# A change to a kernel

A Trainium2 kernel in raw Bass. Each change is traced through the code before it is run; then its result is given, and at the end why.

## The inputs

From the reference program:

~~~python
kernel_name = 'mk_xattn_ffn_d2_seqx_r8_838e70'
~~~

The reference program's inputs, by name, type and shape:

~~~text
x: float32 [128, 64, 128]
ctx_1024: float32 [128, 64, 128]
L0_xattn_igate_w: float32 [8, 384]
L0_xattn_igate_b: float32 [8]
L0_xattn_fgate_w: float32 [8, 384]
L0_xattn_fgate_b: float32 [8]
L0_xattn_ln_scale: float32 [128]
L0_ffn_router_w: float32 [8, 128]
L0_ffn_experts_bias: float32 [8]
L0_ffn_w1: float32 [8, 128, 256]
L0_ffn_w3: float32 [8, 128, 256]
L0_ffn_w2: float32 [8, 256, 128]
L0_ffn_sw1: float32 [1, 128, 256]
L0_ffn_sw3: float32 [1, 128, 256]
L0_ffn_sw2: float32 [1, 256, 128]
L1_xattn_Wq: float32 [128, 128]
L1_xattn_bq: float32 [128]
L1_xattn_Wk: float32 [128, 128]
L1_xattn_bk: float32 [128]
L1_xattn_Wv: float32 [128, 128]
L1_xattn_bv: float32 [128]
L1_xattn_Wp: float32 [128, 128]
L1_xattn_bp: float32 [128]
L1_ffn_w1: float32 [8, 128, 352]
L1_ffn_w3: float32 [8, 128, 352]
L1_ffn_w2: float32 [8, 352, 128]
~~~

## The kernel

This version passes the check below. Parts that the changes do not touch are left out, as marked.

~~~python
from contextlib import ExitStack
import numpy as np
import concourse.bass as bass
from concourse import mybir
F32 = mybir.dt.float32
BF16 = mybir.dt.bfloat16
F16 = mybir.dt.float16
U32 = mybir.dt.uint32
ACT = mybir.ActivationFunctionType
ALU = mybir.AluOpType
AX = mybir.AxisListType
B, S, D = 128, 64, 128
TOKENS = B * S
P = 128
TILES = 4
GROUP = TILES * P
GB = GROUP // S
GROUPS = TOKENS // GROUP
# ... lines 19 to 41 left out
ONE = 1
SLOT_TILES = 2 * TOKENS // GROUP + E0 - 1
REGION = TOKENS + GROUP
SLOT_ROWS = E0 * REGION + GROUP
E1, FF1 = 8, 352
C1 = S // E1
CHUNKS1 = [(c * P, min(P, FF1 - c * P)) for c in range((FF1 + P - 1) // P)]
class Steps:
    def __init__(self, eng, sem):
        self.eng, self.sem, self.base, self.n = eng, sem, 0, 0
# ... lines 52 to 57 left out
class Semaphores:
    def __init__(self):
        self.rooms, self.named = {}, {}
    def clear(self, sp, phase):
        for sem in self.named[phase]:
# ... lines 63 to 65 left out
class Room:
    def __init__(self, nc, ctx, sems, phase):
        self.nc, self.ctx, self.phase, self.all_sems, self.from_zero = nc, ctx, phase, [], []
        self.sems = sems.rooms.setdefault(phase, ExitStack())
        sems.named[phase] = self.all_sems
    def sb(self, name, shape, dt=F32):
        return self.ctx.enter_context(self.nc.sbuf_tensor(f"{self.phase}_{name}", shape, dt))
    def ps(self, name, shape):
        return self.ctx.enter_context(self.nc.psum_tensor(f"{self.phase}_{name}", shape, F32))
    def sem(self, name):
        self.all_sems.append(self.sems.enter_context(self.nc.semaphore(f"{self.phase}_{name}")))
        return self.all_sems[-1]
    def pool_dma_sem(self, name):
        sem = self.sem(name)
        self.from_zero.append(sem)
        return sem
    def start_at_one(self, sp):
        for sem in self.all_sems:
            if sem not in self.from_zero:
                sp.sem_inc(sem, ONE)
    def sem2(self, name):
        return [self.sem(f"{name}{k}") for k in range(2)]
def apart(eng):
    eng.nop(nofuse=True)
class SplitWeights:
    def __init__(self, nc, ctx, sems):
# ... lines 92 to 100 left out
        self.ident = r.sb("ident", [P, P])
        self.loaded, self.step = r.sem("loaded"), r.sem("step")
# ... lines 103 to 106 left out
    def load(self, sp, a):
        self.room.start_at_one(sp)
        sp.dma_start(self.ident[:, :], a["ident"]).then_inc(self.loaded, 16)
        for w, name in enumerate(self.names):
            sp.dma_start(self.raw[w][:, :], a[name].rearrange("d e f -> d (e f)")).then_inc(self.loaded, 16)
    def prepare_vector(self, v, ps):
        step = Steps(v, self.step)
# ... lines 114 to 130 left out
        step(v.scalar_tensor_tensor(out=self.y_unscale[:, :], in0=self.square[:, :], scalar=bound, in1=self.all[:, 3:4],
                                    op0=ALU.mult, op1=ALU.mult))
# ... lines 133 to 154 left out
    def up(self, pe, ps, w, cols, x_hi, x_lo):
        pe.matmul(ps, self.hi[w][:, cols], x_hi, start=True, stop=False)
        pe.matmul(ps, self.hi[w][:, cols], x_lo, start=False, stop=False)
        return pe.matmul(ps, self.lo[w][:, cols], x_hi, start=False, stop=True)
    def down(self, pe, ps, chunk, h_hi, h_lo, first, last):
        cols = slice(chunk * D, (chunk + 1) * D)
        pe.matmul(ps, h_hi, self.hi[2][:, cols], start=first, stop=False)
        pe.matmul(ps, h_hi, self.lo[2][:, cols], start=False, stop=False)
        return pe.matmul(ps, h_lo, self.hi[2][:, cols], start=False, stop=last)
class HeadBuffers:
    def __init__(self, nc, ctx, sems):
        r = self.room = Room(nc, ctx, sems, "heads")
        self.vheads = [r.sb(f"vheads{k}", [P, GB, HP1, 2, VW1]) for k in range(3)]
# ... lines 168 to 183 left out
class LayerNorm:
    def __init__(self, r):
        self.sums = [r.sb(f"sums{k}", [P, TILES, 6]) for k in range(2)]
        self.mv = [r.sb(f"mv{k}", [P, TILES, 2]) for k in range(2)]
        self.rstd = [r.sb(f"rstd{k}", [P, TILES]) for k in range(2)]
        self.shifted = [r.sb(f"shifted{k}", [P, TILES]) for k in range(2)]
        self.power = r.sb("power", [P, TILES])
        self.shifted_done, self.sums_done = r.sem("shifted_done"), r.sem("sums_done")
        self.var_done, self.rstd_done = r.sem("var_done"), r.sem("rstd_done")
    def statistics(self, v, n, k, x):
        for t in range(TILES):
            ins = v.bn_stats(self.sums[k][:, t, :], x[:, t, :])
        ins.then_inc(self.sums_done, 1)
        v.wait_ge(self.sums_done, ONE + n + 1)
        apart(v)
        for t in range(TILES):
            ins = v.bn_aggr(self.mv[k][:, t, :], self.sums[k][:, t, :])
        ins.then_inc(self.var_done, 1)
    def apply(self, v, n, k, x, y):
        v.wait_ge(self.rstd_done, ONE + n + 1)
        for t in range(TILES):
            ins = v.tensor_scalar(y[:, t, :], x[:, t, :], self.mv[k][:, t, 0:1], self.rstd[k][:, t:t + 1],
                                  ALU.subtract, ALU.mult)
        return ins
    def power_const(self, pool):
        pool.memset(self.power[:, :], -0.5).then_inc(self.shifted_done, 1)
    def root(self, pool, n, k):
        pool.wait_ge(self.var_done, ONE + n + 1)
        pool.wait_ge(self.rstd_done, ONE + n)
        apart(pool)
        pool.tensor_scalar(self.shifted[k][:, :], self.mv[k][:, :, 1], LN_EPS, None, ALU.add).then_inc(self.shifted_done, 1)
        pool.wait_ge(self.shifted_done, ONE + n + 2)
        pool.tensor_tensor(self.rstd[k][:, :], self.shifted[k][:, :], self.power[:, :], ALU.pow).then_inc(self.rstd_done, 1)
    def roots(self, pool, groups):
        self.power_const(pool)
        with pool.Fori(0, groups // 2) as j:
            for k in range(2):
                self.root(pool, 2 * j + k, k)
# ... lines 222 to 225 left out
def over_groups(eng, step, n=GROUPS):
# ... lines 227 to 231 left out
def ahead(j, q, n):
    return (j, q + n) if q + n < 4 else (j + 1, q + n - 4)
def before_it(j, q):
    return (j, q - 1) if q else (j - 1, 3)
def over_fours(eng, step, n=GROUPS):
    step(0, 0, True, 3)
    with eng.Fori(0, n // 4 - 1) as j:
        for q in range(1, 4):
            step(j, q, False, 3)
        step(j + 1, 0, False, 3)
    for q in range(1, 4):
        step(n // 4 - 1, q, False, 3 - q)
def whole(t):
    return t[(slice(None),) * len(t.shape)]
def tiles_of(dram, g):
    return dram[bass.ds(g * GROUP, GROUP), :].rearrange("(t p) d -> p t d", p=P)
def phase_gates(nc, sems, a, s):
    with ExitStack() as ctx:
        r = Room(nc, ctx, sems, "gates")
        ident = r.sb("ident", [P, P])
# ... lines 252 to 255 left out
        xn = [r.sb(f"xn{k}", [P, TILES, D]) for k in range(2)]
        xnT = [r.sb(f"xnT{k}", [D, GROUP]) for k in range(2)]
        rows = [r.sb(f"rows{k}", [2 * H0, GROUP]) for k in range(2)]
        ln = LayerNorm(r)
        psT = [r.ps(f"psT{k}", [P, GROUP]) for k in range(2)]
        psG = [r.ps(f"psG{k}", [P, GROUP]) for k in range(2)]
        const_in = r.sem("const_in")
        x_in, ctx_in = [r.sem(f"x_in{q}") for q in range(4)], r.sem2("ctx_in")
        xn_done, turned, summed = r.sem2("xn_done"), r.sem2("turned"), r.sem2("summed")
# ... lines 265 to 278 left out
            def step(j, q, first, left):
                if left >= 3:
                    if not first:
                        bj, bq = before_it(j, q)
                        sp.wait_ge(xn_done[bq % 2], ONE + 2 * bj + bq // 2 + 1)
                        apart(sp)
                    load_x(*ahead(j, q, 3))
                if left >= 1:
                    load_ctx(*ahead(j, q, 1))
# ... lines 288 to 295 left out
        def _(v):
            def statistics(j, q):
                v.wait_ge(x_in[q], ONE + 16 * j + 16)
                ln.statistics(v, 4 * j + q, q % 2, x[q])
            def step(j, q, first, left):
                k = q % 2
                if left >= 1:
                    statistics(*ahead(j, q, 1))
                v.wait_ge(turned[k], ONE + 2 * j + q // 2)
                ln.apply(v, 4 * j + q, k, x[q], xn[k]).then_inc(xn_done[k], 1)
# ... lines 306 to 310 left out
        def _(pe):
            def turn(j, k):
                pe.wait_ge(xn_done[k], ONE + j + 1)
                pe.wait_ge(copied[k], ONE + 2 * j)
                for t in range(TILES):
                    ins = pe.transpose(psT[k][:, t * P:(t + 1) * P], xn[k][:, t, :], ident[:, :])
                ins.then_inc(turned[k], 1)
            def step(j, k, first, last):
                pe.wait_ge(ctx_in[k], ONE + 16 * j + 16)
                pe.wait_ge(copied[k], ONE + 2 * j)
                pe.matmul(psG[k][0:2 * H0, :], wkv[:, :], ctxT[k][:, :], start=True, stop=False)
                if not last:
                    turn(*following(j, k))
                pe.wait_ge(copied[k], ONE + 2 * j + 1)
                pe.matmul(psG[k][0:2 * H0, :], wq[:, :], xnT[k][:, :], start=False, stop=True).then_inc(summed[k], 1)
# ... lines 326 to 329 left out
        def _(act):
            def xnT_out(j, k):
                act.wait_ge(xnT_stored[k], ONE + 16 * j)
                act.wait_ge(turned[k], ONE + j + 1)
                act.activation(xnT[k][:, :], psT[k][:, :], ACT.Copy).then_inc(copied[k], 1)
                act.wait_ge(copied[k], ONE + 2 * j + 1)
                act.dma_start(s["xnT"][:, bass.ds((2 * j + k) * GROUP, GROUP)], xnT[k][:, :]).then_inc(xnT_stored[k], 16)
# ... lines 337 to 354 left out
def phase_decay(nc, sems, a, s, split, heads):
    N = H0 * S
    with ExitStack() as ctx:
        r = Room(nc, ctx, sems, "decay")
        ident = r.sb("ident", [P, P])
# ... lines 360 to 370 left out
        turned, floor_done = r.sem("turned"), r.sem("floor_done")
        parts_done, stored = r.sem("parts_done"), r.sem("stored")
# ... lines 373 to 398 left out
        def _(v):
# ... lines 400 to 411 left out
            for whole, parts in ((neg_peak, m_parts), (am, a_parts)):
                left = whole
                for n in range(NSPLIT):
# ... lines 415 to 418 left out
                    else:
                        step(ins)
                        step(v.tensor_tensor(rest[:, :], left[:, :], parts[:, n, :], ALU.subtract))
                        left = rest
# ... lines 423 to 439 left out
def phase_mlstm(nc, sems, a, s, split, heads, res):
    N = H0 * S
    with ExitStack() as ctx:
# ... lines 443 to 455 left out
        ln = LayerNorm(r)
# ... lines 457 to 459 left out
        const_in = r.sem("const_in")
# ... lines 461 to 465 left out
        h_done, tail_done = r.sem2("h_done"), r.sem2("tail")
# ... lines 467 to 470 left out
        def _(sp):
# ... lines 472 to 478 left out
            def load(j, k, fresh=False):
# ... lines 480 to 502 left out
            def step(j, k, first, last):
                if not last:
                    load(*following(j, k), first)
# ... lines 506 to 560 left out
        def _(v):
# ... lines 562 to 575 left out
            def normalise(j, k):
# ... lines 577 to 618 left out
class Routing:
    def __init__(self, nc, ctx):
        self.x = ctx.enter_context(nc.sbuf_tensor("res_x", [P, GROUPS * TILES, D], F32))
        self.row = ctx.enter_context(nc.sbuf_tensor("res_row", [P, GROUPS * TILES, 2], U32))
        self.slot = ctx.enter_context(nc.sbuf_tensor("res_slot", [P, GROUPS * TILES, 2], U32))
        self.cw = ctx.enter_context(nc.sbuf_tensor("res_cw", [P, GROUPS * TILES, 2], F32))
def phase_moe(nc, sems, a, s, sw, res):
    T4 = TILES * E0
    UNITS = GROUPS + SLOT_TILES
    NB = 5
    with ExitStack() as ctx:
        r = Room(nc, ctx, sems, "moe")
        ident = r.sb("ident", [P, P])
# ... lines 632 to 635 left out
        xn = [r.sb(f"xn{k}", [P, TILES, D]) for k in range(4)]
        xnT = [r.sb(f"xnT{k}", [D, GROUP]) for k in range(2)]
        x_hi = [r.sb(f"x_hi{k}", [D, GROUP], F16) for k in range(2)]
        x_lo = [r.sb(f"x_lo{k}", [D, GROUP], F16) for k in range(2)]
        ln = LayerNorm(r)
# ... lines 641 to 644 left out
        either = [r.sb(f"either{k}", [P, TILES, E0], BF16) for k in range(2)]
# ... lines 646 to 657 left out
        act_g = [r.sb(f"act_g{c}", [P, GROUP]) for c in range(CH0)]
# ... lines 659 to 664 left out
        psT, psR, psK = r.ps("psT", [P, GROUP]), r.ps("psR", [P, 512]), r.ps("psK", [P, 512])
        psG = [r.ps(f"psG{c}", [P, GROUP]) for c in range(CH0)]
        psU = [r.ps(f"psU{c}", [P, GROUP]) for c in range(CH0)]
        psY = r.ps("psY", [P, TILES, D])
        const_in, w_stored = r.sem("const_in"), r.sem("w_stored")
        blank_done, tails_done, tails_in = r.sem("blank"), r.sem("tails"), r.sem("tails_in")
        xn_done, turned, x_hi_done, x_lo_done = r.sem("xn"), r.sem("turned"), r.sem("x_hi"), r.sem("x_lo")
        routed, either_done, counted, placed = r.sem("routed"), r.sem("either"), r.sem("counted"), r.sem("placed")
        scattered = [r.pool_dma_sem(f"scattered{q}") for q in range(4)]
        up_done, silu_done, h_done = r.sem("up"), r.sem("silu"), r.sem2("h")
        hi_done, lo_done, y_done, added = r.sem2("hi"), r.sem2("lo"), r.sem("y"), r.sem("added")
        front_step, gap_done, tanh_done, map_done = r.sem("front_step"), r.sem("gap"), r.sem("tanh"), r.sem("map")
        w_in, xs_in = [r.sem(f"w_in{k}") for k in range(NB)], [r.sem(f"xs_in{k}") for k in range(NB)]
# ... lines 678 to 685 left out
        def _(sp):
# ... lines 687 to 704 left out
            def load(j):
# ... lines 706 to 716 left out
            def store(j):
                sp.wait_ge(added, ONE + GROUPS + j + 1)
                sp.dma_start(s["ys"][j * GROUP:(j + 1) * GROUP, :].rearrange("(p t) d -> p t d", p=P),
                             y[j % 3][:, :, :]).then_inc(y_out[j % 3], 16)
# ... lines 721 to 729 left out
        def _(pool):
            def scatter(g):
                pool.wait_ge(placed, ONE + g + 1)
                for t in range(TILES):
                    for n in range(2):
                        at = res.row[:, g * TILES + t, n:n + 1]
                        pool.indirect_dma_start(out=s["xs"], out_offset=bass.IndirectOffsetOnAxis(ap=at, axis=0),
                                                in_=xn[g % 4][:, t, :], in_offset=None).then_inc(scattered[g % 4], 16)
# ... lines 738 to 753 left out
        def _(pe):
            def turn(u):
                j = u - GROUPS
                if j < 0:
                    pe.wait_ge(xn_done, ONE + u + 1)
# ... lines 759 to 761 left out
                for t in range(TILES):
                    src = xn[u % 4] if j < 0 else xs[j % NB]
                    ins = pe.transpose(psT[:, t * P:(t + 1) * P], src[:, t, :], ident[:, :])
                ins.then_inc(turned, 1)
# ... lines 766 to 794 left out
            def up(u):
                pe.wait_ge(x_lo_done, ONE + u + 1)
                if u >= GROUPS:
                    pe.wait_ge(w_in[(u - GROUPS) % NB], ONE + 16 * ((u - GROUPS) // NB + 1))
                for c in range(CH0):
                    pe.wait_ge(h_done[c], ONE + u)
# ... lines 801 to 804 left out
                    ins.then_inc(up_done, 1)
            def down(u):
# ... lines 807 to 816 left out
                ins.then_inc(y_done, 1)
            pe.wait_ge(const_in, ONE + 16 * len(consts))
# ... lines 819 to 842 left out
        def _(act):
            def xT_out(u):
                act.wait_ge(turned, ONE + u + 1)
# ... lines 846 to 849 left out
                if u >= 2:
                    act.wait_ge(up_done, ONE + CH0 * (u - 1))
                act.activation(x_hi[u % 2][:, :], psT[:, :], ACT.Copy, scale=X_SCALE).then_inc(x_hi_done, 1)
            def gate(u, c):
                act.wait_ge(up_done, ONE + CH0 * u + c + 1)
                act.wait_ge(h_done[c], ONE + u)
                act.activation(act_g[c][:, :], psG[c][:, :], ACT.Silu, scale=sw.unscale[:, 0:1]).then_inc(silu_done, 1)
            def high_part(u, c):
                act.wait_ge(h_done[c], ONE + u + 1)
                if u >= 3:
                    act.wait_ge(y_done, ONE + u - 2)
                act.activation(h_hi[u % 3][c][:, :], hid[u % 2][c][:, :], ACT.Copy).then_inc(hi_done[c], 1)
# ... lines 862 to 884 left out
        def _(v):
            step = Steps(v, front_step)
            def statistics(g):
                ln.statistics(v, g, g % 2, res.x[:, group(g), :])
            def normalise(g):
                if g >= 4:
                    v.wait_ge(scattered[g % 4], 16 * 2 * TILES * (g // 4))
                ln.apply(v, g, g % 2, res.x[:, group(g), :], xn[g % 4]).then_inc(xn_done, 1)
            def low_x(u):
                v.wait_ge(x_hi_done, ONE + u + 1)
                v.scalar_tensor_tensor(out=x_lo[u % 2][:, :], in0=psT[:, :], scalar=X_SCALE, in1=x_hi[u % 2][:, :],
                                       op0=ALU.mult, op1=ALU.subtract).then_inc(x_lo_done, 1)
            def choose(g):
# ... lines 898 to 913 left out
                v.tensor_tensor(either[k][:, :, :], chosen[:, group(g), 0, :], chosen[:, group(g), 1, :], ALU.add).then_inc(either_done, 1)
# ... lines 915 to 921 left out
            def place_(g):
# ... lines 923 to 929 left out
                v.tensor_copy(res.row[:, group(g), :], place[:, group(g), :]).then_inc(placed, 1)
            def gated(u, c):
                v.wait_ge(silu_done, ONE + CH0 * u + c + 1)
                if u >= 2:
                    v.wait_ge(lo_done[c], ONE + u - 1)
                v.scalar_tensor_tensor(out=hid[u % 2][c][:, :], in0=psU[c][:, :], scalar=sw.to_hidden[:, 0:1],
                                       in1=act_g[c][:, :], op0=ALU.mult, op1=ALU.mult).then_inc(h_done[c], 1)
# ... lines 937 to 941 left out
            def add(g):
                v.wait_ge(y_done, ONE + g + 1)
                v.scalar_tensor_tensor(out=res.x[:, group(g), :], in0=psY[:, :, :], scalar=sw.y_unscale[:, 0:1],
                                       in1=res.x[:, group(g), :], op0=ALU.mult, op1=ALU.add).then_inc(added, 1)
            def y_out_(u):
                j = u - GROUPS
                v.wait_ge(y_done, ONE + u + 1)
                if j >= 3:
                    v.wait_ge(y_out[j % 3], ONE + 16 * (j // 3))
                v.tensor_scalar(y[j % 3][:, :, :], psY[:, :, :], sw.y_unscale[:, 0:1], None, ALU.mult).then_inc(added, 1)
            def map_tiles():
                v.wait_ge(counted, ONE + GROUPS + 1)
                step(v.tensor_copy(count[:, :], psK[:, 0:E0]))
                v.tensor_tensor(tails[:, :], count[:, :], region8[:, :], ALU.add).then_inc(tails_done, 1)
# ... lines 956 to 974 left out
                step(v.tensor_tensor(chosen[:, :, :, :].rearrange("p g n e -> p (g n) e"),
                                     chosen[:, :, :, :].rearrange("p g n e -> p (g n) e"),
                                     shift[:, :].unsqueeze(1).to_broadcast([P, GROUPS * TILES * 2, E0]), ALU.mult))
                step(v.tensor_reduce(moved[:, :, :], chosen[:, :, :, :], AX.X, ALU.add))
                step(v.tensor_tensor(res.slot[:, :, :], place[:, :, :], moved[:, :, :], ALU.add))
            def shares():
                v.wait_ge(tanh_done, ONE + 1)
                v.tensor_scalar(res.cw[:, :, 0], tanh[:, :], 0.5, 0.5, ALU.mult, ALU.add)
                step(v.tensor_scalar(res.cw[:, :, 1], tanh[:, :], -0.5, 0.5, ALU.mult, ALU.add))
            step(v.memset(before_[0][:, :], 0.0))
            statistics(0)
            normalise(0)
            statistics(1)
            normalise(1)
            statistics(2)
            low_x(0)
            v.wait_ge(const_in, ONE + 16 * len(consts))
            choose(0)
            for g in range(GROUPS):
                if g + 1 < GROUPS:
                    low_x(g + 1)
                gated(g, 0)
                gated(g, 1)
                if g + 2 < GROUPS:
                    normalise(g + 2)
                if g + 3 < GROUPS:
                    statistics(g + 3)
# ... lines 1002 to 1009 left out
                if g >= 2:
                    add(g - 2)
            map_tiles()
            add(GROUPS - 2)
            add(GROUPS - 1)
            shares()
            low_x(GROUPS)
            for u in range(GROUPS, UNITS):
                if u + 1 < UNITS:
                    low_x(u + 1)
                gated(u, 0)
                gated(u, 1)
                if u >= GROUPS + 2:
# ... lines 1023 to 1029 stand in the diff
        r = Room(nc, ctx, sems, "attn")
        ident, identb = r.sb("ident", [P, P]), r.sb("identb", [P, P], BF16)
        wq, wk, wv, wp = (r.sb(n, [D, D]) for n in ("wq", "wk", "wv", "wp"))
        bq, bk, bvs, bp = r.sb("bq", [D, 1]), r.sb("bk", [D, 1]), r.sb("bvs", [D, P]), r.sb("bp", [P, D])
        qmask, kmask = r.sb("qmask", [D, HN]), r.sb("kmask", [D, HM])
        qbias, kbias, bias = r.sb("qbias", [D, HN]), r.sb("kbias", [D, HM]), r.sb("bias", [P, D])
        sel = r.sb("sel", [P, GB, HM // 2, P], BF16)
        picks = [[r.sb(f"picks{k}{n}", [P, TILES, D]) for n in range(2)] for k in range(2)]
        ctxT = [r.sb(f"ctxT{k}", [D, GROUP]) for k in range(2)]
        xn, xnT = r.sb("xn", [P, TILES, D]), r.sb("xnT", [D, GROUP])
        ln = LayerNorm(r)
        queries = [r.sb(f"queries{q}", [D, GB, HN, S]) for q in range(3)]
        keys = [r.sb(f"keys{q}", [D, GB, HM, S]) for q in range(3)]
        vheads = hb.vheads
        peak = r.sb("peak", [P, HR, GB, HM])
        parts = r.sb("parts", [P, HR, 2, GB, HM], BF16)
# ... lines 1046 to 1048 left out
        heads, headsT = r.sb("heads", [P, TILES, D]), r.sb("headsT", [P, GROUP])
        out = [r.sb(f"out{k}", [P, TILES, D]) for k in range(2)]
        psN, psT = r.ps("psN", [P, HR * 512]), r.ps("psT", [P, HR * 512])
        psO = [r.ps(f"psO{c}", [P, 512]) for c in range(2)]
        psF, psB = r.ps("psF", [P, 512]), r.ps("psB", [P, 512])
        const_in, const_step = r.sem("const_in"), r.sem("const_step")
        ctx_in, stored = r.sem2("ctx_in"), r.sem2("stored")
        picks_in = [r.pool_dma_sem(f"picks_in{k}") for k in range(2)]
        sum_step, x_done, xn_done, xb_done = r.sem("sum_step"), r.sem("x"), r.sem("xn"), r.sem("xb")
        front_full, back_full = r.sem("front_full"), r.sem("back_full")
        K_AT, T_AT, Q_AT, V_AT, FRONT = 1, 2, 3, 4, 4
        k_done, xnT_done, q_done, v_done = r.sem("k"), r.sem("xnT"), r.sem("q"), r.sem("v")
        plain_done, peak_done, parts_step = r.sem("plain"), r.sem("peak"), r.sem("parts_step")
        parts_done, turned, shift_done = r.sem("parts"), r.sem("turned"), r.sem("shift")
        scores_done, prob_done, values_done = r.sem("scores"), r.sem("prob"), r.sem("values")
        inv_done, heads_done, headsT_done, out_done = r.sem("inv"), r.sem("heads"), r.sem("headsT"), r.sem("out")
        consts = tuple((t, a[n]) for t, n in (
            (ident, "ident"), (wq, "wq"), (wk, "wk"), (wv, "wv"), (wp, "wp"), (bq, "bq"), (bk, "bk"), (bvs, "bvs"),
            (bp, "bp"), (qmask, "qmask"), (kmask, "kmask"))) + ((identb, a["identb"].bitcast(BF16)), (sel, a["sel"].bitcast(BF16)))
        LAST = GROUPS + 1
        block = ctx.enter_context(nc.Block())
        def group(g):
            return slice(g * TILES, (g + 1) * TILES)
        def there(g):
            return 0 <= g < GROUPS
# ... lines 1074 to 1079 stand in the diff
                sp.dma_start(ctxT[g % 2][:, :], a["ctxT"][:, g * GROUP:(g + 1) * GROUP]).then_inc(ctx_in[g % 2], 16)
            def store(g):
                sp.wait_ge(out_done, ONE + g + 1)
                rows = s["x3"].rearrange("(e b c) d -> b e c d", e=E1, b=B)
                for b in range(GB):
                    i, b2 = b // 2, b % 2
                    sp.dma_start(rows[g * GB + b:g * GB + b + 1].rearrange("b e c d -> (b e) c d"),
                                 out[g % 2][b2 * S:(b2 + 1) * S, i, :]).then_inc(stored[g % 2], 16)
            load(0)
            for dst, src in consts:
                sp.dma_start(whole(dst), src).then_inc(const_in, 16)
            load(1)
            load(2)
            for g in range(GROUPS):
# ... lines 1094 to 1101 stand in the diff
                if g >= 2:
                    pool.wait_ge(x_done, ONE + g - 1)
                for t in range(TILES):
                    for n in range(2):
                        at = res.slot[:, g * TILES + t, n:n + 1]
                        pool.indirect_dma_start(out=picks[g % 2][n][:, t, :], out_offset=None, in_=s["ys"],
                                                in_offset=bass.IndirectOffsetOnAxis(ap=at, axis=0)).then_inc(picks_in[g % 2], 16)
            def add_bias(g):
                pool.wait_ge(xn_done, ONE + g + 1)
                pool.tensor_tensor(res.x[:, group(g), :], res.x[:, group(g), :], bias[:, :].unsqueeze(1).to_broadcast([P, TILES, D]),
                                   ALU.add).then_inc(xb_done, 1)
            ln.power_const(pool)
            gather(0)
            gather(1)
            ln.root(pool, 0, 0)
            pool.wait_ge(const_step, ONE + 8)
            for g in range(GROUPS):
                if there(g + 2):
                    gather(g + 2)
# ... lines 1121 to 1126 stand in the diff
                pe.wait_ge(ctx_in[g % 2], ONE + 16 * (g // 2 + 1))
                pe.wait_ge(v_done, ONE + g)
                pe.matmul(psF[:, :], wk[:, :], ctxT[g % 2][:, :], start=True, stop=True).then_inc(front_full, 1)
            def turn(g):
                pe.wait_ge(xn_done, ONE + g + 1)
                pe.wait_ge(k_done, ONE + g + 1)
                for t in range(TILES):
                    ins = pe.transpose(psF[:, t * P:(t + 1) * P], xn[:, t, :], ident[:, :])
                ins.then_inc(front_full, 1)
            def q_(g):
                pe.wait_ge(xnT_done, ONE + g + 1)
                pe.matmul(psF[:, :], wq[:, :], xnT[:, :], start=True, stop=True).then_inc(front_full, 1)
            def v_(g):
                pe.wait_ge(q_done, ONE + g + 1)
                for b in range(GB):
# ... lines 1142 to 1158 left out
            def turn_peak(g):
                pe.wait_ge(parts_done, ONE + g + 1)
                pe.matmul(psN[:, 0:P], parts[:, :, :, :, :].rearrange("p r w b m -> p (r w b m)"), identb[:, :],
                          start=True, stop=True).then_inc(turned, 1)
# ... lines 1163 to 1193 left out
            def turn_heads(g):
                pe.wait_ge(heads_done, ONE + 4 * g + 4)
                pe.wait_ge(out_done, ONE + g)
# ... lines 1197 to 1204 left out
            pe.wait_ge(const_in, ONE + 16 * len(consts))
# ... lines 1206 to 1244 left out
        def _(act):
# ... lines 1246 to 1253 left out
            def xnT_out(g):
                act.wait_ge(front_full, ONE + g * FRONT + T_AT)
                act.activation(xnT[:, :], psF[:, :], ACT.Copy).then_inc(xnT_done, 1)
# ... lines 1257 to 1279 left out
            def headsT_out(g):
                act.wait_ge(back_full, ONE + 2 * g + 1)
                act.activation(headsT[:, :], psB[:, :], ACT.Copy).then_inc(headsT_done, 1)
# ... lines 1283 to 1304 left out
        def _(v):
# ... lines 1306 to 1317 left out
            def statistics(g):
                v.wait_ge(x_done, ONE + g + 1)
                ln.statistics(v, g, g % 2, res.x[:, group(g), :])
            def normalise(g):
                v.wait_ge(xnT_done, ONE + g)
                ln.apply(v, g, g % 2, res.x[:, group(g), :], xn).then_inc(xn_done, 1)
# ... lines 1324 to 1329 left out
            def split_peak(g):
                v.wait_ge(peak_done, ONE + 4 * g + 4)
                v.wait_ge(turned, ONE + g)
                left = peak[:, :, :, :]
                v.tensor_scalar(parts[:, :, 0, :, :], left, -1.0, None, ALU.mult).then_inc(parts_step, 1)
                v.wait_ge(parts_step, ONE + g + 1)
                v.scalar_tensor_tensor(out=parts[:, :, 1, :, :], in0=left, scalar=-1.0, in1=parts[:, :, 0, :, :],
                                       op0=ALU.mult, op1=ALU.subtract).then_inc(parts_done, 1)
            def shift_out(g):
                v.wait_ge(turned, ONE + g + 1)
                v.tensor_copy(shift[:, :], psN[:, 0:P]).then_inc(shift_done, 1)
            def heads_out(g, i):
# ... lines 1342 to 1348 left out
                v.tensor_tensor(heads[:, i, :].rearrange("p (h w) -> p h w", w=DH1), o[:, :, 0:DH1],
                                inv[i % 2][:, :].unsqueeze(2).to_broadcast([P, H1, DH1]), ALU.mult).then_inc(heads_done, 1)
            def out_(g):
                v.wait_ge(back_full, ONE + 2 * g + 2)
                v.wait_ge(xb_done, ONE + g + 1)
                if g >= 2:
                    v.wait_ge(stored[g % 2], ONE + 16 * GB * (g // 2))
                v.tensor_tensor(out[g % 2][:, :, :], psB[:, :].rearrange("p (t d) -> p t d", t=TILES), res.x[:, group(g), :],
                                ALU.add).then_inc(out_done, 1)
            v.wait_ge(const_in, ONE + 16 * len(consts))
            for n in range(HN):
                v.tensor_tensor(qbias[:, n:n + 1], bq[:, :], qmask[:, n:n + 1], ALU.mult).then_inc(const_step, 1)
            for m in range(HM):
                v.tensor_tensor(kbias[:, m:m + 1], bk[:, :], kmask[:, m:m + 1], ALU.mult).then_inc(const_step, 1)
            v.wait_ge(const_step, ONE + 7)
            v.tensor_tensor(bias[:, :], psB[:, 0:D], bp[:, :], ALU.add).then_inc(const_step, 1)
            v.wait_ge(const_step, ONE + 8)
            combine(0)
            statistics(0)
            for g in range(-2, LAST):
# ... lines 1369 to 1373 left out
                if there(g + 2):
                    normalise(g + 2)
# ... lines 1376 to 1385 left out
                if there(g - 1):
                    out_(g - 1)
                if there(g + 3):
                    statistics(g + 3)
                if one:
                    peak_of(g + 1, 3)
                    split_peak(g + 1)
                if there(g):
# ... lines 1394 to 1559 stand in the diff
    "floor": ([P, PAIRS, H0], F32),
    "m_rows": ([NSPLIT * 2, B * HP0 * S], BF16),
    "a_rows": ([NSPLIT * 2 * HP0, TOKENS], BF16),
    "xs": ([SLOT_ROWS, D], F32),
    "ys": ([SLOT_TILES * GROUP, D], F32),
    "wtab": ([UNITS0, P, 6, HID0], F16),
    "x3": ([TOKENS, D], F32),
}
def build(nc, a, out):
    s = {n: nc.dram_tensor(f"scratch_{n}", shape, dt).ap() for n, (shape, dt) in SCRATCH.items()}
    s["out"] = out
    sems = Semaphores()
    phase_gates(nc, sems, a, s)
    with ExitStack() as shared:
        res = Routing(nc, shared)
        heads = HeadBuffers(nc, shared, sems)
        with ExitStack() as weights:
            split = SplitWeights(nc, weights, sems)
            with ExitStack() as early:
                split.hold_raw(early)
                heads.hold_first(early)
                phase_decay(nc, sems, a, s, split, heads)
                sems.free("gates")
# ... lines 1583 to 1590 stand in the diff
    return (constant.view(np.uint32) >> 16).astype(np.uint16)
def layouts(i):
    i = {n: np.asarray(v) for n, v in i.items()}
    ctx = i["ctx_1024"].reshape(TOKENS, D)
    rows = lambda v: np.broadcast_to(v, (P, v.shape[0]))
    gates = [i["L0_xattn_igate_w"], i["L0_xattn_fgate_w"]]
    gate = lambda n: np.concatenate([w[:, n * D:(n + 1) * D].T for w in gates], 1)
    units = lambda w, sw: np.concatenate([i[w], i[sw]], 0)
    values = np.zeros((2, S, B, HP0, 2, VW0), np.float32)
    for h in range(2):
        values[h, :, :, :, h, 0:DH0] = ctx.reshape(B, S, HP0, 2, DH0)[:, :, :, h].transpose(1, 0, 2, 3)
# ... lines 1602 to 1610 left out
    first = np.tile(t == 0, H0)
# ... lines 1612 to 1616 left out
    of_b, of_m = np.arange(P) // 4 % GB, np.arange(P) % 4
    sel = ((of_b[:, None, None, None] == np.arange(GB)[None, :, None, None]) &
           (of_m[:, None, None, None] == (2 * np.arange(2)[:, None] + np.arange(P)[None] // S)[None, None]))
    f2 = np.zeros((E1, len(CHUNKS1) * P, D), np.float32)
    f2[:, 0:FF1] = i["L1_ffn_w2"]
    return {
        "x": i["x"].reshape(TOKENS, D),
        "ctxT": ctx.T,
        "ctxT_n": by_n(ctx, HP0).T,
        "values": values.reshape(P, B, HP0, 2 * VW0),
        "ident": np.eye(P, dtype=np.float32),
        "gate_wq": gate(0), "gate_wk": gate(1), "gate_wv": gate(2),
        "gate_b": np.concatenate([i["L0_xattn_igate_b"], i["L0_xattn_fgate_b"]])[:, None],
        "scan_keep": rows(np.where(first, 0.0, 1.0).astype(np.float32)),
        "scan_drop": rows(np.where(first, MASKED, 0.0).astype(np.float32)),
# ... lines 1632 to 1667 left out
~~~

## The check

Each version is built for the chip and then run in the instruction-level simulator with its race detector on. The run must end, and the outputs must be finite and agree with the reference within bounds. A version can fail by a data race, a semaphore race, a deadlock, NaN or inf, wrong values, a read of memory that it has not written, or a refusal by the build. The simulator fills memory that was never written with NaN and refuses most reads of bytes that still belong to an earlier tile. The race detector takes semaphore waits and drains, with what follows from them, as order. Queue order serves between TensorE's matmuls and transposes, except in the row-tile case below; on another engine it does not order a compute instruction's write after an earlier compute instruction's read, whatever the distance. It also counts as data races, when nothing orders them, two engines on one PSUM bank and 32-partition quadrant, reads included; two matmuls from different row tiles of one tiling mode into one bank and quadrant; and two Pool instructions in which different Q7 cores both read or both write the same 16 partitions, the cores being counted from each operand's start partition. A wait on an engine's compute instruction covers its earlier compute instructions. Most reads of SBUF or PSUM bytes last written under another tensor's name are refused, padding included.

## Change 1, to the kernel above

~~~diff
--- before.py
+++ after.py
@@ -1023,7 +1023,7 @@
                     y_out_(u - 2)
             y_out_(UNITS - 2)
             y_out_(UNITS - 1)
-def phase_attention(nc, sems, a, s, hb, res):
+def phase_attention(nc, sems, a, s, hb, res, ffn):
     HN, HM, HR = 2, 4, 2
     RH = D // HR
     with ExitStack() as ctx:
@@ -1074,6 +1074,7 @@
         @block.sync
         def _(sp):
             r.start_at_one(sp)
+            ffn.room.start_at_one(sp)
             def load(g):
                 if g >= 2:
                     sp.wait_ge(v_done, ONE + g - 1)
@@ -1094,8 +1095,15 @@
                 if there(g + 3):
                     load(g + 3)
                 store(g)
-            for k in range(2):
-                sp.wait_ge(stored[k], ONE + 16 * GB * (GROUPS // 2))
+                if g == GROUPS // 2:
+                    sp.dma_start(ffn.ident[:, :], a["ident"]).then_inc(ffn.const_in, 16)
+                    for e in range(2):
+                        ffn.load_weights(sp, a, e)
+                if g == GROUPS // 2 + 2:
+                    for k in range(2):
+                        sp.wait_ge(stored[k], ONE + 16 * GB * (GROUPS // 4))
+                    for p in range(2):
+                        ffn.load(sp, s, p)
         @block.gpsimd
         def _(pool):
             def gather(g):
@@ -1121,6 +1129,8 @@
                 add_bias(g)
                 if there(g + 1):
                     ln.root(pool, g + 1, (g + 1) % 2)
+            ffn.ln.power_const(pool)
+            ffn.ln.root(pool, 0, 0)
         @block.tensor
         def _(pe):
             def k_(g):
@@ -1394,166 +1404,163 @@
                     heads_out(g, 2)
                 if one:
                     shift_out(g + 1)
-def phase_ffn(nc, sems, a, s):
+                if g == GROUPS - 1:
+                    ffn.statistics(v, 0)
+                    ffn.statistics(v, 1)
+            ffn.normalise(v, 0)
+        return stored
+FFN_ORDER = (0, 2, 1) + tuple(range(3, 2 * E1))
+class Ffn:
+    def __init__(self, nc, ctx, sems):
+        NC = len(CHUNKS1)
+        r = self.room = Room(nc, ctx, sems, "ffn")
+        self.ident = r.sb("ident", [P, P])
+        self.w1 = [r.sb(f"w1{w}", [D, FF1]) for w in range(2)]
+        self.w3 = [r.sb(f"w3{w}", [D, FF1]) for w in range(2)]
+        self.w2 = [r.sb(f"w2{w}", [P, NC, D]) for w in range(2)]
+        self.x = [r.sb(f"x{q}", [P, TILES, D]) for q in range(4)]
+        self.xn = r.sb("xn", [P, TILES, D])
+        self.ln = LayerNorm(r)
+        self.const_in, self.w_in, self.x_in = r.sem("const_in"), r.sem2("w_in"), [r.sem(f"x_in{q}") for q in range(4)]
+        self.xn_done, self.turned = r.sem("xn"), r.sem("turned")
+    def load(self, sp, s, p):
+        sp.dma_start(self.x[p % 4][:, :, :], tiles_of(s["x3"], FFN_ORDER[p])).then_inc(self.x_in[p % 4], 16)
+    def load_weights(self, sp, a, e):
+        w = e % 2
+        for dst, src in ((self.w1, "f1"), (self.w3, "f3")):
+            sp.dma_start(dst[w][:, :], a[src][e]).then_inc(self.w_in[w], 16)
+        sp.dma_start(self.w2[w][:, :, :], a["f2"][e]).then_inc(self.w_in[w], 16)
+    def statistics(self, v, p):
+        v.wait_ge(self.x_in[p % 4], ONE + 16 * (p // 4 + 1))
+        self.ln.statistics(v, p, p % 2, self.x[p % 4])
+    def normalise(self, v, p):
+        if p:
+            v.wait_ge(self.turned, ONE + p)
+        self.ln.apply(v, p, p % 2, self.x[p % 4], self.xn).then_inc(self.xn_done, 1)
+def phase_ffn(nc, sems, a, s, early, x3_stored):
     UNITS = 2 * E1
     NC = len(CHUNKS1)
     with ExitStack() as ctx:
-        r = Room(nc, ctx, sems, "ffn")
-        ident = r.sb("ident", [P, P])
-        w1 = [r.sb(f"w1{w}", [D, FF1]) for w in range(2)]
-        w3 = [r.sb(f"w3{w}", [D, FF1]) for w in range(2)]
-        w2 = [r.sb(f"w2{w}", [P, NC, D]) for w in range(2)]
-        x = [r.sb(f"x{q}", [P, TILES, D]) for q in range(4)]
+        r = Room(nc, ctx, sems, "ffn_rest")
+        ln, w1, w3, w2, x, xn = early.ln, early.w1, early.w3, early.w2, early.x, early.xn
         out = [r.sb(f"out{k}", [P, TILES, D]) for k in range(2)]
-        xn, xnT = r.sb("xn", [P, TILES, D]), [r.sb(f"xnT{k}", [D, GROUP]) for k in range(2)]
-        ln = LayerNorm(r)
-        act_g = [r.sb(f"act_g{c}", [P, GROUP]) for c in range(2)]
+        xnT = [r.sb(f"xnT{k}", [D, GROUP]) for k in range(2)]
+        act_g = [r.sb(f"act_g{c}", [P, GROUP]) for c in range(NC)]
         hT = [[r.sb(f"hT{k}{c}", [P, GROUP]) for c in range(NC)] for k in range(2)]
         psT = r.ps("psT", [P, GROUP])
-        psG = [r.ps(f"psG{c}", [P, GROUP]) for c in range(2)]
-        psU = [r.ps(f"psU{c}", [P, GROUP]) for c in range(2)]
-        psY = [r.ps(f"psY{k}", [P, TILES, D]) for k in range(2)]
-        const_in, w_in, x_in = r.sem("const_in"), r.sem2("w_in"), [r.sem(f"x_in{q}") for q in range(4)]
-        xn_done, turned, xnT_done = r.sem2("xn"), r.sem("turned"), r.sem2("xnT")
-        up_done, silu_done, h_done = r.sem("up"), r.sem("silu"), r.sem("h")
-        y_done, out_done, stored = r.sem2("y"), r.sem2("out"), r.sem2("stored")
+        psG = [r.ps(f"psG{c}", [P, GROUP]) for c in range(NC)]
+        psU = [r.ps(f"psU{c}", [P, GROUP]) for c in range(NC)]
+        psY = r.ps("psY", [P, TILES, D])
+        xnT_done, up_done, silu_done, h_done = r.sem("xnT"), r.sem("up"), r.sem("silu"), r.sem("h")
+        y_done, out_done, stored = r.sem("y"), r.sem("out"), r.sem2("stored")
+        last_of = {e: max(p for p in range(UNITS) if FFN_ORDER[p] // 2 == e) for e in range(E1)}
         block = ctx.enter_context(nc.Block())
         @block.sync
         def _(sp):
             r.start_at_one(sp)
-            sp.dma_start(ident[:, :], a["ident"]).then_inc(const_in, 16)
-            def load(j, q):
-                sp.dma_start(x[q][:, :, :], tiles_of(s["x3"], 4 * j + q)).then_inc(x_in[q], 16)
-            def load_weights(j, w):
-                e = 2 * j + w
-                sp.wait_ge(y_done[1], ONE + e - 1)
-                apart(sp)
-                sp.dma_start(w1[w][:, :], a["f1"][bass.ds(e, 1)].rearrange("e d f -> (e d) f")).then_inc(w_in[w], 16)
-                sp.dma_start(w3[w][:, :], a["f3"][bass.ds(e, 1)].rearrange("e d f -> (e d) f")).then_inc(w_in[w], 16)
-                sp.dma_start(w2[w][:, :, :], a["f2"][bass.ds(e, 1)].rearrange("e p c d -> (e p) c d")).then_inc(w_in[w], 16)
-            def store(j, q):
-                k = q % 2
-                sp.wait_ge(out_done[k], ONE + 2 * j + q // 2 + 1)
-                apart(sp)
-                sp.dma_start(tiles_of(s["out"], 4 * j + q), out[k][:, :, :]).then_inc(stored[k], 16)
-            def step(j, q, first, left):
-                if not first:
-                    store(*before_it(j, q))
-                if left >= 3:
-                    load(*ahead(j, q, 3))
-                if q == 0 or q == 2 and left >= 3:
-                    nj, nq = ahead(j, q, 2)
-                    load_weights(nj, nq // 2)
-            for q in range(3):
-                load(0, q)
-            for dst, src in ((w1, "f1"), (w3, "f3")):
-                sp.dma_start(dst[0][:, :], a[src][0]).then_inc(w_in[0], 16)
-            sp.dma_start(w2[0][:, :, :], a["f2"][0]).then_inc(w_in[0], 16)
-            over_fours(sp, step, UNITS)
-            store(UNITS // 4 - 1, 3)
+            def store(p):
+                sp.wait_ge(out_done, ONE + p + 1)
+                sp.dma_start(tiles_of(s["out"], FFN_ORDER[p]), out[p % 2][:, :, :]).then_inc(stored[p % 2], 16)
+            for k in range(2):
+                sp.wait_ge(x3_stored[k], ONE + 16 * GB * (GROUPS // 2))
+            early.load(sp, s, 2)
+            early.load(sp, s, 3)
+            for p in range(1, UNITS):
+                store(p - 1)
+                if p + 3 < UNITS:
+                    early.load(sp, s, p + 3)
+                e = FFN_ORDER[p - 1] // 2
+                if last_of[e] == p - 1 and e + 2 < E1:
+                    early.load_weights(sp, a, e + 2)
+            store(UNITS - 1)
             for k in range(2):
                 sp.wait_ge(stored[k], ONE + 16 * (UNITS // 2))
         @block.gpsimd
         def _(pool):
-            ln.roots(pool, UNITS)
+            for p in range(1, UNITS):
+                ln.root(pool, p, p % 2)
         @block.tensor
         def _(pe):
-            def turn(j, q):
-                k, m = q % 2, 2 * j + q // 2
-                pe.wait_ge(xn_done[k], ONE + m + 1)
-                pe.wait_ge(xnT_done[1 - k], ONE + m + k)
+            def turn(p):
+                pe.wait_ge(early.xn_done, ONE + p + 1)
+                pe.wait_ge(xnT_done, ONE + p)
                 for t in range(TILES):
-                    ins = pe.transpose(psT[:, t * P:(t + 1) * P], xn[:, t, :], ident[:, :])
-                ins.then_inc(turned, 1)
-            def up(j, q, c):
-                u, k, w = 4 * j + q, q % 2, q // 2
-                g = (NC * q + c) % 2
+                    ins = pe.transpose(psT[:, t * P:(t + 1) * P], xn[:, t, :], early.ident[:, :])
+                ins.then_inc(early.turned, 1)
+            def up(p, c):
+                w = FFN_ORDER[p] // 2 % 2
                 f, m = CHUNKS1[c]
-                if c:
-                    pe.wait_ge(h_done, ONE + NC * u + c - 1)
-                else:
-                    pe.wait_ge(h_done, ONE + NC * u)
-                pe.matmul(psG[g][0:m, :], w1[w][:, f:f + m], xnT[k][:, :], start=True, stop=True)
-                pe.matmul(psU[g][0:m, :], w3[w][:, f:f + m], xnT[k][:, :], start=True, stop=True).then_inc(up_done, 1)
-            def down(j, q):
-                u, k, w = 4 * j + q, q % 2, q // 2
-                pe.wait_ge(h_done, ONE + NC * (u + 1))
-                pe.wait_ge(out_done[k], ONE + 2 * j + q // 2)
+                if p:
+                    pe.wait_ge(h_done, ONE + NC * (p - 1) + c + 1)
+                pe.matmul(psG[c][0:m, :], w1[w][:, f:f + m], xnT[p % 2][:, :], start=True, stop=True)
+                pe.matmul(psU[c][0:m, :], w3[w][:, f:f + m], xnT[p % 2][:, :], start=True, stop=True).then_inc(up_done, 1)
+            def down(p):
+                w = FFN_ORDER[p] // 2 % 2
+                pe.wait_ge(h_done, ONE + NC * (p + 1))
+                pe.wait_ge(out_done, ONE + p)
                 for t in range(TILES):
                     for c, (f, m) in enumerate(CHUNKS1):
-                        ins = pe.matmul(psY[k][:, t, :], hT[k][c][0:m, t * P:(t + 1) * P], w2[w][0:m, c, :],
+                        ins = pe.matmul(psY[:, t, :], hT[p % 2][c][0:m, t * P:(t + 1) * P], w2[w][0:m, c, :],
                                         start=(c == 0), stop=(c == NC - 1))
-                ins.then_inc(y_done[k], 1)
-            def step(j, q, first, left):
-                k, w = q % 2, q // 2
-                pe.wait_ge(w_in[w], ONE + 48 * (j + 1))
-                pe.wait_ge(xnT_done[k], ONE + 2 * j + q // 2 + 1)
-                up(j, q, 0)
-                if not first:
-                    down(*before_it(j, q))
-                up(j, q, 1)
-                if left >= 1:
-                    turn(*ahead(j, q, 1))
-                up(j, q, 2)
-            pe.wait_ge(const_in, ONE + 16)
-            turn(0, 0)
-            over_fours(pe, step, UNITS)
-            down(UNITS // 4 - 1, 3)
+                ins.then_inc(y_done, 1)
+            pe.wait_ge(early.const_in, ONE + 16)
+            turn(0)
+            for p in range(UNITS):
+                e = FFN_ORDER[p] // 2
+                pe.wait_ge(early.w_in[e % 2], ONE + 48 * (e // 2 + 1))
+                pe.wait_ge(xnT_done, ONE + p + 1)
+                up(p, 0)
+                up(p, 1)
+                if p:
+                    down(p - 1)
+                if p + 1 < UNITS:
+                    turn(p + 1)
+                up(p, 2)
+            down(UNITS - 1)
         @block.scalar
         def _(act):
-            def xnT_out(j, q):
-                k, m = q % 2, 2 * j + q // 2
-                act.wait_ge(turned, ONE + 4 * j + q + 1)
-                act.wait_ge(y_done[k], ONE + m)
-                act.activation(xnT[k][:, :], psT[:, :], ACT.Copy).then_inc(xnT_done[k], 1)
-            def step(j, q, first, left):
-                u = 4 * j + q
-                for c, (f, m) in enumerate(CHUNKS1):
-                    g = (NC * q + c) % 2
-                    act.wait_ge(up_done, ONE + NC * u + c + 1)
-                    if c:
-                        act.wait_ge(h_done, ONE + NC * u + c - 1)
-                    else:
-                        act.wait_ge(h_done, ONE + NC * u)
-                    act.activation(act_g[g][0:m, :], psG[g][0:m, :], ACT.Silu).then_inc(silu_done, 1)
-                    if left >= 1 and c == 1:
-                        xnT_out(*ahead(j, q, 1))
-            xnT_out(0, 0)
-            over_fours(act, step, UNITS)
+            def xnT_out(p):
+                act.wait_ge(early.turned, ONE + p + 1)
+                if p >= 2:
+                    act.wait_ge(up_done, ONE + NC * (p - 1))
+                act.activation(xnT[p % 2][:, :], psT[:, :], ACT.Copy).then_inc(xnT_done, 1)
+            def gate(p, c):
+                f, m = CHUNKS1[c]
+                act.wait_ge(up_done, ONE + NC * p + c + 1)
+                if p:
+                    act.wait_ge(h_done, ONE + NC * (p - 1) + c + 1)
+                act.activation(act_g[c][0:m, :], psG[c][0:m, :], ACT.Silu).then_inc(silu_done, 1)
+            xnT_out(0)
+            for p in range(UNITS):
+                gate(p, 0)
+                gate(p, 1)
+                if p + 1 < UNITS:
+                    xnT_out(p + 1)
+                gate(p, 2)
         @block.vector
         def _(v):
-            def statistics(j, q):
-                v.wait_ge(x_in[q], ONE + 16 * (j + 1))
-                ln.statistics(v, 4 * j + q, q % 2, x[q])
-            def normalise(j, q):
-                ln.apply(v, 4 * j + q, q % 2, x[q], xn).then_inc(xn_done[q % 2], 1)
-            def gated(j, q, c):
-                u, k = 4 * j + q, q % 2
+            def gated(p, c):
                 f, m = CHUNKS1[c]
-                g = (NC * q + c) % 2
-                v.wait_ge(silu_done, ONE + NC * u + c + 1)
-                v.tensor_tensor(hT[k][c][0:m, :], act_g[g][0:m, :], psU[g][0:m, :], ALU.mult).then_inc(h_done, 1)
-            def out_(j, q):
-                k, n = q % 2, 2 * j + q // 2
-                v.wait_ge(y_done[k], ONE + n + 1)
-                v.wait_ge(stored[k], ONE + 16 * n)
-                v.tensor_tensor(out[k][:, :, :], psY[k][:, :, :], x[q][:, :, :], ALU.add).then_inc(out_done[k], 1)
-            def step(j, q, first, left):
-                v.wait_ge(y_done[q % 2], ONE + 2 * j + q // 2)
-                gated(j, q, 0)
-                if left >= 1:
-                    normalise(*ahead(j, q, 1))
-                if not first:
-                    out_(*before_it(j, q))
-                gated(j, q, 1)
-                gated(j, q, 2)
-                if left >= 2:
-                    statistics(*ahead(j, q, 2))
-            statistics(0, 0)
-            normalise(0, 0)
-            statistics(0, 1)
-            over_fours(v, step, UNITS)
-            out_(UNITS // 4 - 1, 3)
+                v.wait_ge(silu_done, ONE + NC * p + c + 1)
+                if p >= 2:
+                    v.wait_ge(y_done, ONE + p - 1)
+                v.tensor_tensor(hT[p % 2][c][0:m, :], act_g[c][0:m, :], psU[c][0:m, :], ALU.mult).then_inc(h_done, 1)
+            def out_(p):
+                v.wait_ge(y_done, ONE + p + 1)
+                if p >= 2:
+                    v.wait_ge(stored[p % 2], ONE + 16 * (p // 2))
+                v.tensor_tensor(out[p % 2][:, :, :], psY[:, :, :], x[p % 4][:, :, :], ALU.add).then_inc(out_done, 1)
+            for p in range(UNITS):
+                gated(p, 0)
+                if p + 1 < UNITS:
+                    early.normalise(v, p + 1)
+                gated(p, 1)
+                if p:
+                    out_(p - 1)
+                gated(p, 2)
+                if p + 2 < UNITS:
+                    early.statistics(v, p + 2)
+            out_(UNITS - 1)
 SCRATCH = {
     "xnT": ([D, TOKENS], F32),
     "gates": ([B, 2 * H0, S], F32),
@@ -1583,8 +1590,9 @@
                 phase_mlstm(nc, sems, a, s, split, heads, res)
                 sems.free("decay")
             phase_moe(nc, sems, a, s, split, res)
-        phase_attention(nc, sems, a, s, heads, res)
-    phase_ffn(nc, sems, a, s)
+        ffn = Ffn(nc, shared, sems)
+        x3_stored = phase_attention(nc, sems, a, s, heads, res, ffn)
+        phase_ffn(nc, sems, a, s, ffn, x3_stored)
     for phase in list(sems.rooms):
         sems.free(phase)
 def bf16_bits(constant):
~~~

### Trace

1. Hunks in order.
 - `phase_attention` gains `ffn`.
 - Attention sp: calls `ffn.room.start_at_one(sp)`. At g == 8 it loads `ffn.ident` and weights 0 and 1. At g == 10 it waits on `stored` and loads x[0], x[1]. The final `stored` wait is removed.
 - Attention pool: `ffn.ln.power_const` and root 0 after its loop.
 - Attention vector: statistics 0 and 1 at g == 15, `normalise(v, 0)` after the loop, `return stored`.
 - New `FFN_ORDER` = 0, 2, 1, 3, 4 ... 15, and class `Ffn`.
 - `phase_ffn` is rewritten unrolled, with psT, psG×3, psU×3, psY and new counts.
 - `build`: `Ffn` lives in `shared`, made after the MoE weights close.

2. Constants: GROUPS = 16, GB = 8, UNITS = 16, NC = 3 with chunks (0,128), (128,128), (256,96). PSUM in `ffn_rest` is 1 + 3 + 3 + 1 = 8 banks of 2 KiB, exactly the eight the Trainium skill gives. Attention's own eight (psN 2, psT 2, psO 2, psF, psB) close with its ctx, and `Ffn` has no PSUM. It fits.

3. SBUF. `Ffn` takes 512 + 2816 + 2816 + 3072 + 8192 + 2048 + 336 = 19792 bytes per partition. It coexists with res (34304), heads and attention (70792 printed plus lines 1046-1048). That is about 125 KB before the left-out tensors and vheads, whose widths are left out. The exact total cannot be formed, but the distance to 208 KiB is wide. Semaphores: 13 + 8 replace 25.

4. Which x3 rows do the early loads need? `"(e b c) d -> b e c d"` with e = 8, b = 128, c = 8 puts a row at 1024e + 8b + c. Tile 0 is rows 0-511: e = 0, b 0-63. Tile 2 is rows 1024-1535: e = 1, b 0-63. Group g writes b 8g to 8g+7, so both tiles need groups 0-7 only. Groups 8-15 write b 64-127, which is disjoint from them. Tiles 1 and 3 need groups 8-15.

5. Is `ONE + 16 * GB * (GROUPS // 4)` = 513 a safe wait at g == 10, with later stores on the same semaphores? A partial count from store(8) or store(10) could in principle stand in for store(6). By then sp has passed `out_done` >= 12 in store(10). `out_(8)` waited `stored[0]` >= 513 before store(8) could be issued, so only groups 0, 2, 4, 6 could supply it. `out_(10)` waited 641. `out_(9)` waited `stored[1]` >= 513 before store(9) existed. The value and the order are both established before sp waits, so no other increment decides it. Closed through the `out_done` chain.

6. The removed final wait. Stores 14 and 15 may still read attention's `out[k]` after its ctx closes. Does `ffn_rest` write those bytes? It allocates 4096 + 4096 + 6144 + 12288 = 26624 bytes. Attention, from the same base, places ident through LayerNorm (25224), queries and keys (to 62088), peak, parts, the left-out tensors, heads, headsT and then `out`: offset above 66000. The 26624 bytes reach only into the first queries tensor under stack placement. Constants, ctxT and picks loaded there were waited for by their consumers. No overlap. In DRAM, `x3_stored` >= 1025 precedes loads 2 and 3; all later loads follow on the same sp stream after that wait.

7. First writes and counts of `Ffn`. sp adds ONE to each semaphore at the attention block's start, and the ffn block does not add it again. `x_in[0]` reaches 17 and `statistics(v, 0)` waits 17. `const_in` 17 and `w_in` 49 are waited by PE in the ffn block. `shifted_done`: 1 + memset 1 + tensor_scalar 1 = 3, and root 0 waits ONE + 0 + 2 = 3, so both must land. Every read has its own writer.

8. Deadlock in attention? Vector at g == 15 waits x_in, issued by sp at g == 10 after store(10). `out_(10)` runs at vector g == 11, earlier. Pool's root 0 waits `var_done` 2, and pool's loop ends on `xn_done` of group 15, made at vector g == 13. `normalise(v, 0)` then waits pool's rstd. No cycle.

9. Ffn trips. p = 0: PE does turn(0), up(0,0), up(0,1). Vector gated(0,0) follows Silu; normalise(1) waits `turned` 2, made by turn(0). PE turn(1) waits `xn_done` 3. ACT gate(0,1), then xnT_out(1), then gate(0,2).
 p = 5: gated(5,0) waits `y_done` 5, i.e. down(3), which frees hT[1]. normalise(6) waits `turned` 7, i.e. turn(5). PE down(4) waits h_done 16 (gated(4,2)) and `out_done` 5 (out_(3)), both from vector trip 4. out_(4) then waits `y_done` 6.
 p = 15: no turn, then down(15), out_(15), store(15). Final stored is 1 + 128, as waited. No cycle.

10. PSUM ownership. up(p,c) waits h_done 1 + 3(p-1) + c + 1, which is gated(p-1,c). That gated had waited the Silu, so both psG[c] and psU[c] readers are done. psT: turn(p) waits `xnT_done` ONE + p. psY: down(p) waits `out_done` ONE + p. Are four groups in one psY bank harmful, given that `first_mm` clears the whole bank's bits? Each t finishes its three chunks before the next start, so no open group loses its bits; the skill's PSUM rule is met.

11. SBUF reuse. xnT_out(p) waits `up_done` 1 + 3(p-1): every up of p-2. act_g[c]: gate waits gated(p-1,c). out[p%2]: p = 2 and 3 wait 17, p = 4 waits 33, with one store in flight each. x[(p+3)%4] is loaded after store(p-1), which waited out_(p-1), its last reader.

12. LayerNorm write after read on vector, which queue order does not cover. statistics(p+2) rewrites sums and mv read by bn_aggr(p) and apply(p). normalise(p+1) stands before it; it waited rstd of p+1, whose root waited `var_done`, covering bn_aggr(p). It also waited `turned` ONE + p + 1, so turn(p), which had waited `xn_done` of apply(p). Closed. rstd[k] by root(p+2) follows bn_aggr(p+2), hence that chain too.

13. Weights. Slots go e%2: p = 0, 2 use w0 and p = 1, 3 use w1. `last_of[0]` = 2, so weights 2 are loaded at sp trip 3 after store(2), when up and down of p = 2 are complete. `last_of[1]` = 3 gives trip 4. PE at p = 4 waits 1 + 96, supplied by sp trip 3, which needs only out_(2) in vector trip 3. statistics(4) needs load(4) at sp trip 1, after out_(0) in vector trip 1. Both progress.

14. Operands: gated and `out_` each take one PSUM and one SBUF input, all from partition 0; Pool touches SBUF only; the 96-row chunk reads exactly the 96 rows written. Legal.

15. No fault stands. The riskiest new access is the early load of tiles 0 and 2 from x3 beside later stores. It is closed by the `out_` waits on `stored` carried to sp by `out_done`, and by the disjoint rows. The residual risk is the unseen allocator and left-out lines. The forecast is a pass.

Verdict before the run: it passes the check (chance of passing: 85 in 100).

### Result

The version failed with a semaphore race.

~~~text
SemaphoreRace: Activation (I-15554) waits for semaphore $120 ffn_rest_up >= 2, which can be met by SP (I-14886) (incremented it to 1), PE (I-15065) (incremented it to 2) and also by PE (I-15065) (incremented it to 2), PE (I-15067) (incremented it to 3): on hardware the wait may pass after either.
~~~

## Trying a fix

ACT's wait is the `up_done` wait of `gate(0, 0)`, for ONE + 1 = 2. It should count SP's `start_at_one` (to 1) and PE's `up(0, 0)` (to 2). The message's other account lets `up(0, 0)` and `up(0, 1)` make 2 without SP. SP starts `xnT_done` first, then `up_done`, `silu_done`, `h_done`, `y_done`, `out_done`. PE's `turn(0)` waits only for `xnT_done` >= ONE, so nothing puts `up_done`'s start before PE's increments. The old `up` waited for `h_done` at ONE + 0, which followed that start; the new `if p:` dropped it. `silu_done` and `h_done` have the same gap. A wait for `out_done` at ONE before `turn(0)` orders all six starts; a restored `h_done` wait would also serve, but later.

~~~diff
--- before.py
+++ after.py
@@ -1505,4 +1505,5 @@
                 ins.then_inc(y_done, 1)
             pe.wait_ge(early.const_in, ONE + 16)
+            pe.wait_ge(out_done, ONE)
             turn(0)
             for p in range(UNITS):
~~~

Every first compute increment in `ffn_rest` descends from `turn(0)`, so each now follows its start. The new wait counts SP's increment alone: `out_(0)` increments `out_done` only after `down(0)`, later on PE. SP starts `stored` itself before its stores. SP needs nothing from PE before its starts, so no cycle appears, and no count or space changes. The remaining risk is a later fault that this stop hid; the other printed waits recount cleanly, which favours a pass. Chance of passing: 86 in 100.

The patched version passed the check.

The run confirms that one PE wait suffices in the simulator; the patched version was not run on a chip. It cures the fault by real order and keeps the whole change, giving up only a start of `turn(0)` before the `out_done` start. "`turn(0)` waits only for `xnT_done` >= ONE" omits `early.xn_done`. "SP needs nothing from PE before its starts" holds inside the ffn block only: `store(15)`, earlier on SP, needs PE's attention work, which stands ahead of the new wait on PE.

## Why change 1 failed

Where a wait counts a semaphore's initial increment, each increment that it does not count must be kept from standing in for one that it counts, as it is when ordered after the wait or after all that it counts, the initial one included. Here `up(0, 1)` was ordered neither after ACT's wait nor after SP's start of `up_done`. The old block issued the `const_in` DMA behind `start_at_one`, and PE waited for it before `turn(0, 0)`. The change fed `early.const_in` from the attention block, so that wait says nothing of the new room's starts; dropping the first `h_done` wait in `up` and the old `y_done` wait in `xnT_out`, both at ONE, took away further protections.

By the code's arithmetic only the checker objects: a late ONE makes a wait pass later, never earlier, and it does arrive (not run).

The trace in hindsight. Step 7 came nearest: "sp adds ONE to each semaphore at the attention block's start, and the ffn block does not add it again". That holds for the `ffn` room only; the block adds ONE to the eight semaphores of `ffn_rest`, and no step asked what orders that before the other engines use them.

Step 1 listed the attention call but not `r.start_at_one(sp)` in `phase_ffn`. Step 9 took 1 as a given starting value, as in "h_done 16" and "`out_done` 5"; the counts are right, but the order of the first increment was assumed.

Following `up_done` from SP to `gate(0, 0)` would have found the gap. Step 15's finding that no fault stands is false.

To carry over. When a change moves a phase's first loads into an earlier block, check each wait that counts a semaphore's initial increment: no increment that the wait does not count may be able to stand in for one that it counts, and none can if it is ordered after the wait, or after all the increments that the wait counts. Ordering the initial increment before every other engine's first increment of that semaphore is a simple way to keep the initial increment from being late.
